# A change to a kernel

A Trainium2 kernel in raw Bass. Each change is traced through the code before it is run; then its result is given, and at the end why.

## The inputs

From the reference program:

~~~python
kernel_name = 'mk_xattn_seq_d1_seqx_r2_5eebc4'
~~~

The reference program's inputs, by name, type and shape:

~~~text
x: float32 [2, 2048, 512]
ctx_768: float32 [2, 77, 384]
mask_BxS2_if1: int32 [2, 77]
L0_xattn_Wq: float32 [512, 4096]
L0_xattn_Wk: float32 [384, 4096]
L0_xattn_Wv: float32 [384, 4096]
L0_xattn_Wo: float32 [4096, 512]
L0_xattn_gamma: float32 [512]
L0_xattn_beta: float32 [512]
~~~

## The kernel

This version passes the check below. Parts that the changes do not touch are left out, as marked.

~~~python
from contextlib import ExitStack
import concourse.bass as bass
from concourse import mybir
F32 = mybir.dt.float32
F32R = mybir.dt.float32r
I32 = mybir.dt.int32
ALU = mybir.AluOpType
ACT = mybir.ActivationFunctionType
AX_X = mybir.AxisListType.X
P = 128
BANK = 512
EPS = 1e-5
DMA_INC = 16
HALF_LOWEST = -3.0e38
PAD_FROM = 96
class Shapes:
    def __init__(self, x_tiles, ctx_t, w_proj, w_out, mask):
        self.tiles = x_tiles.shape[0]
        self.model_t = x_tiles.shape[2]
        self.model = self.model_t * P
        self.ctx_t = ctx_t.shape[1]
        self.toks = ctx_t.shape[2]
# ... lines 23 to 27 left out
        self.half = self.row // 2
        self.key_t = -(-self.row // P)
# ... lines 30 to 33 left out
    def key_rows(self, j):
        return min(P, self.row - j * P)
def transposes_during(s):
    plan, j = [], 0
    for h in range(s.heads + 1):
        ready = []
        while j < s.key_t and j * P + s.key_rows(j) <= s.keys * h:
            ready += [(j, b) for b in range(s.batches)]
            j += 1
        plan.append(ready)
    return plan
def build(nc, x_tiles, x_rows, ctx_t, wk, wq_t, wv, wo, mask, gamma, beta, out):
    s = Shapes(x_tiles, ctx_t, wk, wo, mask)
    T, H, USES = s.tiles, s.heads, 2 * s.heads
    W_RING, XT_RING, X_RING, OUT_RING = 3, 2, 3, 3
    CHUNK = 2
    CHUNKS = T // CHUNK
    WARM_UP = 7
    FULL_PROJ, FULL_OUT = 3, 1
    NPAIRS = T // 2
    A11, A12, A22, S1, S2, S3, S4 = range(7)
    T1, T2, T4, T3 = range(4)
    PRODUCTS, SPLITS, COMBINED = 7, 4, 5
    KT = s.model_t // 2
    T_STEPS = {T1: 3, T2: 5, T4: 7, T3: 10}
    T_PARTS = [(n, b) for n in (T1, T2, T4, T3) for b in range(s.batches)]
# ... lines 60 to 64 left out
    with ExitStack() as stack:
        def sb(name, shape, dt=F32):
            return stack.enter_context(nc.sbuf_tensor(name, shape, dt))
        def sem(name):
            return stack.enter_context(nc.semaphore(name))
        ctx_sb = sb("ctx_sb", [P, s.ctx_t, s.toks])
        with ExitStack() as split:
            ctx_split = split.enter_context(nc.sbuf_tensor("ctx_split", [P, s.ctx_t, 2 * s.toks], F32R))
        t_lo1 = sb("t_lo1", [P, 3, KT, s.half], F32R)
        identity = sb("identity", [P, P])
        gamma_sb = sb("gamma_sb", [P, s.model])
# ... lines 76 to 79 left out
        minus_half = sb("minus_half", [P, 1])
        zeros = sb("zeros", [P, s.model], mybir.dt.bfloat16)
        with ExitStack() as late:
            def lt(name, shape, dt=F32):
                return late.enter_context(nc.sbuf_tensor(name, shape, dt))
# ... lines 85 to 95 left out
        with ExitStack() as raw:
            w_proj_sb = [raw.enter_context(nc.sbuf_tensor(f"w_proj{n}", [P, s.dim_t, s.ctx_t, P], F32))
                         for n in range(W_RING)]
            w_out_sb = [raw.enter_context(nc.sbuf_tensor(f"w_out{n}", [P, s.model_t, s.dim_t, P], F32))
# ... lines 100 to 102 left out
        with ExitStack() as values:
            v_t = [values.enter_context(nc.sbuf_tensor(f"v_t{n}", [P, s.dim_t, s.toks], F32)) for n in range(2)]
        kv_t = [sb(f"kv_t{n}", [P, s.dim_t, 2 * s.toks], F32R) for n in range(2)]
        with ExitStack() as spare:
            t_tmp3 = spare.enter_context(nc.sbuf_tensor("t_tmp3", [P, KT, s.half], F32))
        rest = [sb(f"rest{n}", [P, 2, s.toks]) for n in range(2)]
        with ExitStack() as spare:
            t_tmp4 = [spare.enter_context(nc.sbuf_tensor(f"t_tmp4_{b}", [P, KT, s.half], F32)) for b in range(s.batches)]
# ... lines 111 to 116 left out
        with ExitStack() as early:
            w_proj_hi = [early.enter_context(nc.sbuf_tensor(f"w_proj_hi{n}", [P, s.dim_t, s.ctx_t, P], F32R))
# ... lines 119 to 122 left out
        t_hi, t_lo = [t_hi0, t_hi1], [t_lo0, t_lo1]
        c12 = sb("c12", [P, s.half])
        sb("gap2", [P, 288])
        prob1 = sb("prob1", [P, s.row])
        neg_max = [sb(f"neg_max{n}", [P, H]) for n in range(2)]
        sums = [sb(f"sums{n}", [P, H]) for n in range(2)]
        inv_sums = sb("inv_sums", [P, H])
        stats = sb("stats", [P, 1, 6])
        mean_var = [sb(f"mean_var{n}", [P, 2]) for n in range(2)]
        var_eps0 = sb("var_eps0", [P, 1])
        rstd0 = sb("rstd0", [P, 1])
        with nc.sbuf_tensor("w_out_hi0", [P, s.model_t, s.dim_t, P], F32R) as w_out_hi0, \
                nc.sbuf_tensor("vw_t", [P, s.model_t, s.batches, s.row], F32) as vw_t:
            w_out_hi = [w_out_hi0, w_out_hi1]
        c2 = sb("c2", [P, s.row])
        u2_w2 = sb("u2_w2", [P, 2, s.half])
        u2, w2 = u2_w2[:, 0, :], u2_w2[:, 1, :]
        prob = [sb("prob0", [P, s.row]), prob1]
        assert s.dim_t * s.toks == s.row
        kv_full = prob1[:, :].rearrange("p (m k) -> p m k", m=s.dim_t)
        pt_hi = [sb(f"pt_hi{n}", [P, s.key_t, P], F32R) for n in range(2)]
        pt_lo = [sb(f"pt_lo{n}", [P, s.key_t, P], F32R) for n in range(2)]
        resid = sb("resid", [P, s.model])
        centred = [sb(f"centred{n}", [P, s.model]) for n in range(2)]
        out_sb = [sb(f"out_sb{n}", [P, s.model]) for n in range(OUT_RING)]
        var_eps = [var_eps0, sb("var_eps1", [P, 1])]
        rstd = [rstd0, sb("rstd1", [P, 1])]
        stats_last = sb("stats_last", [P, 2, 6])
        pairs = [stack.enter_context(nc.psum_tensor(f"pair{n}", [P, 2, 512], F32)) for n in range(4)]
        ps_scores = pairs[1::-1]
        bank_a, bank_b = ps_scores[0][:, 0, :], ps_scores[0][:, 1, :]
        bank_d, bank_e = ps_scores[1][:, 0, :], ps_scores[1][:, 1, :]
        ps_pt = pairs[2]
        pt_blocks = ps_pt[:, :, :].rearrange("p a n -> p (a n)")[:, 0:s.key_t * P]\
            .rearrange("p (j q) -> p j q", q=P)
# ... lines 158 to 160 left out
        def ps_vw(h, b):
            return (ps_proj[1] if h < H - 1 else ps_proj[0] if h < H else ps_outp[1])[:, b, :]
# ... lines 163 to 169 left out
        ld_x = [sem(f"ld_x{n}") for n in range(X_RING)]
        stored = [sem(f"stored{n}") for n in range(OUT_RING)]
        stored_last = sem("stored_last")
        pe_proj, pe_outp, pe_vw = sem("pe_proj"), sem("pe_outp"), sem("pe_vw")
        pe_pt, pe_out = sem("pe_pt"), sem("pe_out")
        pe_last, pe_prod = sem("pe_last"), sem("pe_prod")
        act_ctx_hi, act_p_hi, act_o_hi = sem("act_ctx_hi"), sem("act_p_hi"), sem("act_o_hi")
        act_kv_hi, act_a_hi, act_vw_t, act_vw_hi = sem("act_kv_hi"), sem("act_a_hi"), sem("act_vw_t"), sem("act_vw_hi")
        act_exp, act_pt_hi = sem("act_exp"), sem("act_pt_hi")
        act_scaled, act_t_hi, act_xo_hi, act_s1 = sem("act_scaled"), sem("act_t_hi"), sem("act_xo_hi"), sem("act_s1")
        act_exp_a = sem("act_exp_a")
        dve_mask, dve_ctx_lo, dve_o_lo = sem("dve_mask"), sem("dve_ctx_lo"), sem("dve_o_lo")
        dve_kv_lo, dve_rest = sem("dve_kv_lo"), sem("dve_rest")
        dve_a_lo, dve_vw_lo = sem("dve_a_lo"), sem("dve_vw_lo")
        dve_max, dve_inv, dve_prob = sem("dve_max"), sem("dve_inv"), sem("dve_prob")
        dve_pt_lo, dve_resid, dve_stats, dve_mv = sem("dve_pt_lo"), sem("dve_resid"), sem("dve_stats"), sem("dve_mv")
        dve_ve, dve_rows, dve_t, dve_t_lo = sem("dve_ve"), sem("dve_rows"), sem("dve_t"), sem("dve_t_lo")
        dve_comb, dve_half_max = sem("dve_comb"), sem("dve_half_max")
        dve_centred, dve_zero, dve_pad, dve_last = sem("dve_centred"), sem("dve_zero"), sem("dve_pad"), sem("dve_last")
        pool_const, pool_p_lo = sem("pool_const"), sem("pool_p_lo")
        pool_rstd, pool_out = sem("pool_rstd"), sem("pool_out")
        pool_sum, pool_xo_lo = sem("pool_sum"), sem("pool_xo_lo")
        LAST = T - 1
        COLS = s.model // 2
        def last_cols(half):
            return ps_out[:, LAST % 2, 0:COLS] if half == 0 else bank_a[:, 0:COLS]
        def use(n, ring):
            return DMA_INC * (n // ring + 1)
        def first(pair):
            return pair[:, :, 0:s.toks]
        def second(pair):
            return pair[:, :, s.toks:2 * s.toks]
        def by_batch(ap):
            return ap.rearrange("p m (b k) -> p m b k", b=s.batches)
        def head_cols(t, half, h):
            return t[:, 2 * half:2 * half + 2, :, h * s.keys:(h + 1) * s.keys]
        def tile_cols(w, m):
            return w[:, m, :, :]
        def half_cols(w, half):
            return w[:, 2 * half:2 * half + 2, :, :]
        def block_of(chunk, tile, half):
            cols = slice(half * KT * P, (half + 1) * KT * P)
            return xt_in[chunk % XT_RING][:, tile, cols].rearrange("p (k q) -> p k q", q=P)
        def right(a, b, half, cols):
            return a[:, half * KT:(half + 1) * KT, b, cols * s.half:(cols + 1) * s.half]
        def t_at(t, a, n, b):
            return right(a, b, 0, 1) if n == T3 else t[b][:, n, :, :]
        def whole(u):
            return u < FULL_PROJ or u >= H
        def whole_out(u):
            return u < FULL_OUT or u >= H
        def value_of(u):
            return kv_full if u < FULL_OUT else v_t[u % 2][:, :, :]
        def use_w_out(u):
            return use(u - (W_RING if u % W_RING == 0 else 0), W_RING)
        def use_w_proj(u):
            return use(u - (W_RING if u % W_RING < 2 else 0), W_RING)
        def row_of(t):
            return t.rearrange("p a n -> p (a n)")[:, 0:s.row].rearrange("p (k n) -> p k n", k=KT)
        t_tmp = [[row_of(xt_in[0][:, :, :]), prob1[:, :].rearrange("p (k n) -> p k n", k=KT), t_tmp4[0][:, :, :]],
                 [row_of(xt_in[1][:, :, :]), t_tmp3[:, :, :], t_tmp4[1][:, :, :]]]
        T_IN = {T1: 0, T2: 1, T4: 0, T3: 2}
        def right_steps(b):
            x, y, z = t_tmp[b]
            hi = [[right(a_hi, b, half, cols).bitcast(F32) for cols in range(2)] for half in range(2)]
            lo = [[right(a_lo, b, half, cols).bitcast(F32) for cols in range(2)] for half in range(2)]
            return [(y, hi[0][1], hi[0][0], ALU.subtract), (z, y, lo[0][1], ALU.add), (x, z, lo[0][0], ALU.subtract),
                    (z, hi[1][1], x, ALU.subtract), (y, z, lo[1][1], ALU.add),
                    (z, hi[1][0], y, ALU.subtract), (x, z, lo[1][0], ALU.add),
                    (z, hi[1][1], hi[0][1], ALU.subtract), (y, z, lo[1][1], ALU.add), (z, y, lo[0][1], ALU.subtract)]
        t_steps = [right_steps(b) for b in range(s.batches)]
        def steps_of(n):
            return range(T_STEPS[n - 1] if n else 0, T_STEPS[n])
        def t_done(n, b):
            ahead = [part for part in T_PARTS if t_no[part] <= t_no[n, b]]
            return sum(len(steps_of(m)) for m, _ in ahead)
        def batch_of(p):
            return 2 * p // s.per_batch
# ... lines 248 to 253 left out
            def load_xt(c):
                if c < XT_RING:
                    sp.wait_ge(act_t_hi, len(T_PARTS))
                    sp.wait_ge(dve_t_lo, len(T_PARTS))
                else:
                    sp.wait_ge(act_xo_hi, SPLITS * (c - XT_RING + 1))
                    sp.wait_ge(pool_sum, 4 * (c - XT_RING + 1))
                    sp.wait_ge(pool_xo_lo, SPLITS * (c - XT_RING + 1))
                sp.dma_start(xt_in[c % XT_RING][:, :, :], xt_v[:, CHUNK * c:CHUNK * (c + 1), :])\
                  .then_inc(ld_xt[c % XT_RING], DMA_INC)
            def load_x(c):
                if c >= X_RING:
                    sp.wait_ge(dve_resid, CHUNK * (c - X_RING + 1))
                sp.dma_start(x_in[c % X_RING][:, :, :], x_v[:, CHUNK * c:CHUNK * (c + 1), :])\
                  .then_inc(ld_x[c % X_RING], DMA_INC)
            def load_w_proj(u):
                src = (wk, wv)[u // H][u % H]
                if u >= W_RING:
                    sp.wait_ge(pe_proj, 2 * (u - W_RING + 1))
                if u == 0:
                    for m in range(1, s.dim_t, 2):
                        sp.dma_start(tile_cols(w_proj_sb[0], m), tile_cols(src, m)).then_inc(ld_first[m], DMA_INC)
                elif u == 1:
                    for m in range(1, s.dim_t, 2):
                        sp.dma_start(tile_cols(w_proj_sb[1], m), tile_cols(src, m)).then_inc(ld_second[m], DMA_INC)
                else:
                    sp.dma_start(w_proj_sb[u % W_RING][:, :, :, :], src).then_inc(ld_w_proj[u % W_RING], DMA_INC)
            def load_w_out(u):
                src = (wq_t, wo)[u // H][u % H]
                if u >= W_RING:
                    sp.wait_ge(pe_outp, 2 * (u - W_RING + 1))
                if u == 0:
                    for half in range(2):
                        sp.dma_start(half_cols(w_out_sb[0], half), half_cols(src, half)).then_inc(ld_third[half], DMA_INC)
                else:
                    sp.dma_start(w_out_sb[u % W_RING][:, :, :, :], src).then_inc(ld_w_out[u % W_RING], DMA_INC)
# ... lines 290 to 323 left out
        def _(pe):
            def short_product(pair, bank, w_hi, w_lo, moving, m, tiles):
                steps = [(w, n, k) for k in range(tiles) for w, n in ((w_hi, 2 * s.toks), (w_lo, s.toks))]
                steps[-2:] = steps[:-3:-1]
                for at, (w, n, k) in enumerate(steps):
                    mm = pe.matmul(pair[:, bank, 0:n], w[:, m, k, :], moving[:, k, 0:n],
                                   start=(at == 0), stop=(at == len(steps) - 1))
                return mm
            def full_product(pair, bank, w, moving, m, tiles):
                for k in range(tiles):
                    mm = pe.matmul(pair[:, bank, 0:s.toks], w[:, m, k, :], moving[:, k, 0:s.toks],
                                   start=(k == 0), stop=(k == tiles - 1))
                return mm
            def wait_kv(u, half):
                if whole_out(u):
                    pe.wait_ge(act_kv_hi, 2 * u + half + 1)
                else:
                    pe.wait_ge(dve_kv_lo, 2 * (u - FULL_OUT) + half + 1)
# ... lines 342 to 355 left out
            def project(u):
                for m in range(s.dim_t):
                    half = m // 2
                    if m % 2 == 0:
                        pe.wait_ge(act_p_hi, 2 * (u - FULL_PROJ) + half + 1)
                        pe.wait_ge(pool_p_lo, 2 * (u - FULL_PROJ) + half + 1)
                        wait_kv(u - 1, half)
                    mm = short_product(ps_proj[half], m % 2, w_proj_hi[u % 2], w_proj_lo[u % W_RING],
                                       ctx_split, m, s.ctx_t)
                    if m % 2:
                        mm.then_inc(pe_proj, 1)
            def wait_out(u, half):
                if u < H:
                    pe.wait_ge(dve_a_lo, 2 * u + half + 1)
                else:
                    pe.wait_ge(act_vw_t, 2 * (u - H) + half + 1)
# ... lines 372 to 386 left out
            def out_product(u):
                wait_kv(u, 1)
                for m in range(s.model_t):
                    half = m // 2
                    if m % 2 == 0:
                        pe.wait_ge(act_o_hi, 2 * (u - FULL_OUT) + half + 1)
                        pe.wait_ge(dve_o_lo, 2 * (u - FULL_OUT) + half + 1)
                        wait_out(u - 1, half)
                    mm = short_product(ps_outp[half], m % 2, w_out_hi[u % 2], w_out_lo[u % W_RING],
                                       kv_t[u % 2], m, s.dim_t)
                    if m % 2:
                        mm.then_inc(pe_outp, 1)
# ... lines 399 to 412 left out
            def product(p, bank, left, right_hi, right_lo, begin=True):
                hi, lo = xo_hi[p % 2], xo_lo[p % 2]
                passes = [(hi, right_hi), (hi, right_lo), (lo, right_hi)]
                for k in range(KT):
                    for n, (xs, r) in enumerate(passes):
                        mm = pe.matmul(bank[:, 0:s.half], xs[:, left, k, :], r[:, k, :],
                                       start=(begin and k == 0 and n == 0),
                                       stop=(k == KT - 1 and n == len(passes) - 1),
                                       skip_group_check=not begin)
                mm.then_inc(pe_prod, 1)
            def first_products(p):
# ... lines 424 to 430 left out
                else:
                    pe.wait_ge(act_exp_a, p)
                pe.wait_ge(act_xo_hi, SPLITS * p + 1)
                pe.wait_ge(pool_xo_lo, SPLITS * p + 1)
# ... lines 435 to 441 left out
                if p == 0:
                    transpose_vw(H)
                    pe.wait_ge(dve_vw_lo, sum(len(part) for part in plan[:H]))
                product(p, bank_d, S1, t_at(t_hi, a_hi, T1, b), t_at(t_lo, a_lo, T1, b))
            def product_on_a(p):
                b = batch_of(p)
                pe.wait_ge(act_s1, p + 1)
                product(p, bank_a, A12, right(a_hi, b, 1, 0), right(a_lo, b, 1, 0), False)
            def second_products(p):
                b = batch_of(p)
                pe.wait_ge(act_xo_hi, SPLITS * p + 4)
                pe.wait_ge(pool_xo_lo, SPLITS * p + 3)
                pe.wait_ge(dve_comb, COMBINED * p + 1)
                product(p, bank_b, S3, t_at(t_hi, a_hi, T3, b), t_at(t_lo, a_lo, T3, b))
                pe.wait_ge(dve_comb, COMBINED * p + 2)
                product(p, bank_d, S4, right(a_hi, b, 1, 1), right(a_lo, b, 1, 1))
                pe.wait_ge(pool_xo_lo, SPLITS * p + 4)
                pe.wait_ge(dve_comb, COMBINED * p + 3)
                product(p, bank_b, A22, t_at(t_hi, a_hi, T4, b), t_at(t_lo, a_lo, T4, b), False)
            def transpose_prob(i):
                pe.wait_ge(dve_prob, i + 1)
                if i >= 1:
                    pe.wait_ge(dve_pt_lo, i)
                for j in range(s.key_t):
                    rows = s.key_rows(j)
                    mm = pe.transpose(ps_pt[0:rows, j // 4, (j % 4) * P:(j % 4 + 1) * P],
                                      prob[i % 2][:, j * P:j * P + rows], identity[:, :])
                mm.then_inc(pe_pt, 1)
            def out_rows(i):
                b = i // s.per_batch
                pe.wait_ge(dve_pt_lo, i + 1)
                if i >= 2:
                    pe.wait_ge(dve_centred, i - 1)
                hi, lo = pt_hi[i % 2], pt_lo[i % 2]
                passes = [(hi, vw_hi), (hi, vw_lo), (lo, vw_hi)]
                for j in range(s.key_t):
                    for n, (ps, v) in enumerate(passes):
                        mm = pe.matmul(ps_out[:, i % 2, 0:s.model], ps[:, j, :], v[:, b, j, :],
                                       start=(j == 0 and n == 0),
                                       stop=(j == s.key_t - 1 and n == len(passes) - 1))
                mm.then_inc(pe_out, 1)
            def last_out_rows():
                b = LAST // s.per_batch
                pe.wait_ge(dve_pt_lo, LAST + 1)
                pe.wait_ge(dve_centred, LAST - 1)
                pe.wait_ge(act_exp, LAST)
                hi, lo = pt_hi[LAST % 2], pt_lo[LAST % 2]
                passes = [(hi, vw_hi), (hi, vw_lo), (lo, vw_hi)]
                for half in range(2):
                    cols = slice(half * COLS, (half + 1) * COLS)
                    for j in range(s.key_t):
                        for n, (ps, v) in enumerate(passes):
                            mm = pe.matmul(last_cols(half), ps[:, j, :], v[:, b, j, cols],
                                           start=(j == 0 and n == 0),
                                           stop=(j == s.key_t - 1 and n == len(passes) - 1))
                    mm.then_inc(pe_last, 1)
            pe.wait_ge(dve_zero, 1)
            for _ in range(WARM_UP):
                pe.matmul(pairs[3][:, 0, 0:s.model], zeros[:, 0:P], zeros[:, :], start=True, stop=True)
            pe.wait_ge(ld_ctx, DMA_INC)
            project_full(0)
            for u in range(USES):
                if u + 1 < USES and whole(u + 1):
                    project_full(u + 1)
# ... lines 506 to 521 left out
            second_products(1)
            pe.wait_ge(dve_vw_lo, len(groups))
            out_rows(0)
            transpose_prob(1)
# ... lines 526 to 540 left out
        def _(act):
# ... lines 542 to 545 left out
            def round_ctx():
                act.wait_ge(ld_ctx, DMA_INC)
                act.activation(ctx_split[:, :, 0:s.toks], ctx_sb[:, :, :], ACT.Copy).then_inc(act_ctx_hi, 1)
            def round_w_proj(u):
                act.wait_ge(ld_w_proj[u % W_RING], use_w_proj(u))
                if u >= FULL_PROJ + 2:
                    act.wait_ge(pe_proj, 2 * (u - 1))
                for half in range(2):
                    act.activation(half_cols(w_proj_hi[u % 2], half), half_cols(w_proj_sb[u % W_RING], half),
                                   ACT.Copy).then_inc(act_p_hi, 1)
            def round_w_out(u):
                act.wait_ge(ld_w_out[u % W_RING], use_w_out(u))
                if u >= FULL_OUT + 2:
                    act.wait_ge(pe_outp, 2 * (u - 1))
                for half in range(2):
                    act.activation(half_cols(w_out_hi[u % 2], half), half_cols(w_out_sb[u % W_RING], half),
                                   ACT.Copy).then_inc(act_o_hi, 1)
            def round_kv(u):
                if u >= 2:
                    act.wait_ge(pe_outp, 2 * (u - 1))
                to = value_of(u) if whole_out(u) else kv_t[u % 2]
                for half in range(2):
                    act.wait_ge(pe_proj, 2 * u + half + 1)
                    act.activation(to[:, 2 * half:2 * half + 2, 0:s.toks], first(ps_proj[half]),
                                   ACT.Copy, scale=kv_scale[u]).then_inc(act_kv_hi, 1)
            def take_out_product(u, half):
                act.wait_ge(pe_outp, 2 * u + half + 1)
                to, done = (a_hi, act_a_hi) if u < H else (vw_t, act_vw_t)
                act.activation(head_cols(to, half, u % H), by_batch(first(ps_outp[half])), ACT.Copy).then_inc(done, 1)
            def split_vw(h):
                for j, b in plan[h]:
                    rows = s.key_rows(j)
                    act.wait_ge(pe_vw, group_no[j, b] + 1)
                    if rows < P:
                        act.wait_ge(dve_pad, 2 * s.batches)
                    act.activation(vw_hi[0:rows, b, j, :], ps_vw(h, b)[0:rows, 0:s.model], ACT.Copy)\
                       .then_inc(act_vw_hi, 1)
            def exps_first(p):
                i = 2 * p
                act.wait_ge(dve_half_max, p + 1)
                for h in range(H):
                    if h == H // 2:
                        e.then_inc(act_exp_a, 1)
                        act.wait_ge(dve_max, i + 1)
                    at = h % (H // 2) * s.keys
                    src = (bank_a if h < H // 2 else c12)[:, at:at + s.keys]
                    e = act.activation(prob[i % 2][:, h * s.keys:(h + 1) * s.keys], src, ACT.Exp,
                                       bias=neg_max[i % 2][:, h:h + 1], accum_out=sums[i % 2][:, h:h + 1])
                e.then_inc(act_exp, 1)
            def exps_second(p):
                i = 2 * p + 1
                act.wait_ge(dve_max, i + 1)
                for h in range(H):
                    cols = slice(h * s.keys, (h + 1) * s.keys)
                    e = act.activation(prob[i % 2][:, cols], c2[:, cols], ACT.Exp,
                                       bias=neg_max[i % 2][:, h:h + 1], accum_out=sums[i % 2][:, h:h + 1])
                e.then_inc(act_exp, 1)
            def round_t(n, b):
                act.wait_ge(dve_t, t_done(n, b))
                act.activation(t_at(t_hi, a_hi, n, b), t_tmp[b][T_IN[n]], ACT.Copy).then_inc(act_t_hi, 1)
            def round_blocks(p):
                c = p
                act.wait_ge(ld_xt[c % XT_RING], use(c, XT_RING))
                if p >= 2:
                    act.wait_ge(pe_prod, PRODUCTS * (p - 1))
# ... lines 611 to 614 left out
                act.activation(xo_hi[p % 2][:, A11:A12 + 1, :, :],
                               xt_in[c % XT_RING][:, 0, :].rearrange("p (b k q) -> p b k q", b=2, q=P),
                               ACT.Copy).then_inc(act_xo_hi, 1)
                act.activation(xo_hi[p % 2][:, A22, :, :], block_of(c, 1, 1), ACT.Copy).then_inc(act_xo_hi, 1)
            def round_sums(p):
                act.wait_ge(pool_sum, 4 * p + 2)
                act.activation(xo_hi[p % 2][:, S1:S2 + 1, :, :], x_sum[:, 0:2, :, :], ACT.Copy).then_inc(act_xo_hi, 1)
                act.wait_ge(pool_sum, 4 * p + 4)
                act.activation(xo_hi[p % 2][:, S3:S4 + 1, :, :], x_sum[:, 2:4, :, :], ACT.Copy).then_inc(act_xo_hi, 1)
            def copy_s1(p):
                act.wait_ge(pe_prod, PRODUCTS * p + 1)
                if p > 0:
                    act.wait_ge(dve_comb, COMBINED * (p - 1) + 1)
                act.activation(s1[:, :], bank_a[:, 0:s.half], ACT.Copy).then_inc(act_s1, 1)
            def split_pt(i):
                act.wait_ge(pe_pt, i + 1)
                if i >= 2:
                    act.wait_ge(pe_out, i - 1)
                act.activation(pt_hi[i % 2][:, :, :], pt_blocks, ACT.Copy).then_inc(act_pt_hi, 1)
            def scale(i):
                c = centred[i % 2][:, :]
                act.wait_ge(pool_rstd, i + 1)
                act.wait_ge(dve_centred, i + 1)
                act.activation(c, c, ACT.Copy, scale=rstd[i % 2][:, 0:1]).then_inc(act_scaled, 1)
            round_ctx()
            round_kv(0)
            for u in range(USES):
                if u + 1 < USES:
                    round_kv(u + 1)
# ... lines 644 to 680 left out
                    round_blocks(p + 1)
                    round_sums(p + 1)
                split_pt(a - 1)
                exps_first(p)
                scale(a - 3)
                exps_second(p)
            split_pt(T - 2)
            scale(T - 4)
            split_pt(T - 1)
            scale(T - 3)
            scale(T - 2)
            act.wait_ge(dve_last, 2)
            act.dma_start(out[LAST * P:T * P, COLS:s.model], out_sb[LAST % OUT_RING][:, COLS:s.model])\
               .then_inc(stored_last, DMA_INC)
        @block.vector
        def _(dve):
            dve.memset(zeros[:, :], 0.0).then_inc(dve_zero, 1)
            for v in (vw_hi, vw_lo):
                for b in range(s.batches):
                    dve.memset(v[PAD_FROM:P, b, s.key_t - 1, :].bitcast(F32), 0.0).then_inc(dve_pad, 1)
            def split_ctx():
                dve.wait_ge(act_ctx_hi, 1)
                dve.tensor_tensor(ctx_split[:, :, s.toks:2 * s.toks], ctx_sb[:, :, :],
                                  ctx_split[:, :, 0:s.toks].bitcast(F32), ALU.subtract).then_inc(dve_ctx_lo, 1)
            def bias_of_mask():
                dve.wait_ge(ld_mask, DMA_INC)
                dve.tensor_scalar(mask_low[:, :], mask_sb[:, :], 0.0, HALF_LOWEST, ALU.is_equal, ALU.mult)\
                   .then_inc(dve_mask, 1)
            def split_w_out(u):
                for half in range(2):
                    dve.wait_ge(act_o_hi, 2 * (u - FULL_OUT) + half + 1)
                    dve.tensor_tensor(half_cols(w_out_lo[u % W_RING], half), half_cols(w_out_sb[u % W_RING], half),
                                      half_cols(w_out_hi[u % 2], half).bitcast(F32), ALU.subtract)\
                       .then_inc(dve_o_lo, 1)
            rests = [0]
            def next_rest():
                rests[0] += 1
                return rest[rests[0] % 2]
            def split_kv(u):
                for half in range(2):
                    tiles = kv_t[u % 2][:, 2 * half:2 * half + 2, :]
                    dve.wait_ge(act_kv_hi, 2 * u + half + 1)
                    if whole(u):
                        dve.scalar_tensor_tensor(out=tiles[:, :, s.toks:2 * s.toks], in0=first(ps_proj[half]),
                                                 scalar=kv_scale[u], in1=tiles[:, :, 0:s.toks].bitcast(F32),
                                                 op0=ALU.mult, op1=ALU.subtract).then_inc(dve_kv_lo, 1)
                        continue
                    r = next_rest()
                    dve.scalar_tensor_tensor(out=r[:, :, :], in0=first(ps_proj[half]), scalar=kv_scale[u],
                                             in1=tiles[:, :, 0:s.toks].bitcast(F32), op0=ALU.mult,
                                             op1=ALU.subtract).then_inc(dve_rest, 1)
                    dve.wait_ge(dve_rest, rests[0])
                    dve.scalar_tensor_tensor(out=tiles[:, :, s.toks:2 * s.toks], in0=second(ps_proj[half]),
                                             scalar=kv_scale[u], in1=r[:, :, :], op0=ALU.mult, op1=ALU.add)\
                       .then_inc(dve_kv_lo, 1)
            def take_out_product(u, half):
                pair = ps_outp[half]
                if u < FULL_OUT:
                    dve.wait_ge(act_a_hi, 2 * u + half + 1)
                    dve.tensor_tensor(head_cols(a_lo, half, u), by_batch(first(pair)),
                                      head_cols(a_hi, half, u).bitcast(F32), ALU.subtract).then_inc(dve_a_lo, 1)
                else:
                    r = by_batch(next_rest()[:, :, :])
# ... lines 744 to 749 left out
            def split_vw(h):
                for j, b in plan[h]:
                    rows = s.key_rows(j)
                    dve.wait_ge(act_vw_hi, group_no[j, b] + 1)
                    if rows < P:
                        dve.wait_ge(dve_pad, 2 * s.batches)
                    dve.tensor_tensor(vw_lo[0:rows, b, j, :], ps_vw(h, b)[0:rows, 0:s.model],
                                      vw_hi[0:rows, b, j, :].bitcast(F32), ALU.subtract).then_inc(dve_vw_lo, 1)
            def rows_for_mask():
                dve.wait_ge(pe_outp, 2 * (USES - 1))
                dve.wait_ge(pool_const, 2)
                dve.tensor_tensor(two_ones[:, :], identity[:, 0:1].to_broadcast([P, P]),
                                  identity[:, 1:2].to_broadcast([P, P]), ALU.add).then_inc(dve_rows, 1)
                dve.wait_ge(dve_mask, 1)
                for b in range(s.batches):
                    low = mask_low[:, b * s.keys:(b + 1) * s.keys].unsqueeze(1).to_broadcast([P, H // 2, s.keys])
                    dve.tensor_scalar(mask_rows[:, b, :].rearrange("p (h k) -> p h k", h=H // 2), low, 1.0, None,
                                      ALU.mult).then_inc(dve_rows, 1)
# ... lines 768 to 781 left out
            def split_t(n, b):
                dve.wait_ge(act_t_hi, t_no[n, b])
                dve.tensor_tensor(t_at(t_lo, a_lo, n, b), t_tmp[b][T_IN[n]],
                                  t_at(t_hi, a_hi, n, b).bitcast(F32), ALU.subtract).then_inc(dve_t_lo, 1)
            def combine_first(p):
                add_u2(p)
                add_w2(p)
            def add_u2(p):
                dve.wait_ge(pe_prod, PRODUCTS * p + 2)
                dve.wait_ge(act_s1, p + 1)
                if p > 0:
                    dve.wait_ge(dve_comb, COMBINED * p)
                dve.tensor_tensor(u2, bank_b[:, 0:s.half], s1[:, :], ALU.add).then_inc(dve_comb, 1)
            def add_w2(p):
                dve.wait_ge(pe_prod, PRODUCTS * p + 3)
                dve.wait_ge(dve_comb, COMBINED * p + 1)
                dve.tensor_tensor(w2, bank_d[:, 0:s.half], u2, ALU.add).then_inc(dve_comb, 1)
            def combine_c22(p):
                dve.wait_ge(pe_prod, PRODUCTS * p + 5)
                dve.wait_ge(dve_comb, COMBINED * p + 2)
                if p > 0:
                    dve.wait_ge(act_exp, 2 * p)
                dve.tensor_tensor(c2[:, s.half:s.row], bank_b[:, 0:s.half], w2, ALU.add).then_inc(dve_comb, 1)
            def max_of(to, src, heads):
                return dve.tensor_reduce(to, src.rearrange("p (h k) -> p h k", h=heads), AX_X, ALU.max, negate=True)
            def max_c11(p):
                a = 2 * p
                dve.wait_ge(pe_prod, PRODUCTS * p + 4)
                if p > 0:
                    dve.wait_ge(act_exp, a - 1)
                max_of(neg_max[a % 2][:, 0:H // 2], bank_a[:, 0:s.half], H // 2).then_inc(dve_half_max, 1)
            def combine_c12(p):
                a = 2 * p
                dve.wait_ge(pe_prod, PRODUCTS * p + 6)
                dve.tensor_tensor(c12[:, :], bank_d[:, 0:s.half], w2, ALU.add).then_inc(dve_comb, 1)
                dve.wait_ge(dve_comb, COMBINED * p + 4)
                max_of(neg_max[a % 2][:, H // 2:H], c12[:, :], H // 2).then_inc(dve_max, 1)
            def combine_c21(p):
                a = 2 * p
                dve.wait_ge(pe_prod, PRODUCTS * p + 7)
                dve.tensor_tensor(c2[:, 0:s.half], bank_b[:, 0:s.half], u2, ALU.add).then_inc(dve_comb, 1)
                dve.wait_ge(dve_comb, COMBINED * p + 5)
                dve.wait_ge(act_exp, a)
                max_of(neg_max[(a + 1) % 2][:, :], c2[:, :], H).then_inc(dve_max, 1)
            def normalise(i):
                inv = bank_e[:, 0:H]
                dve.wait_ge(act_exp, i + 1)
                if i > 0:
                    dve.wait_ge(dve_prob, i)
                dve.reciprocal(inv, sums[i % 2][:, :]).then_inc(dve_inv, 1)
                dve.wait_ge(dve_inv, i + 1)
                by_head = prob[i % 2][:, :].rearrange("p (h k) -> p h k", h=H)
                dve.tensor_tensor(by_head, by_head, inv.unsqueeze(2).to_broadcast([P, H, s.keys]),
                                  ALU.mult).then_inc(dve_prob, 1)
            def split_pt(i):
                dve.wait_ge(act_pt_hi, i + 1)
                dve.tensor_tensor(pt_lo[i % 2][:, :, :], pt_blocks, pt_hi[i % 2][:, :, :].bitcast(F32),
                                  ALU.subtract).then_inc(dve_pt_lo, 1)
            def residual(i):
                c = i // CHUNK
                dve.wait_ge(pe_out, i + 1)
                dve.wait_ge(ld_x[c % X_RING], use(c, X_RING))
                dve.wait_ge(dve_centred, i)
                if i == 0:
                    dve.wait_ge(ld_gamma, DMA_INC)
                y = ps_out[:, i % 2, 0:s.model]
                dve.tensor_tensor(y, ps_out[:, i % 2, 0:s.model], x_in[c % X_RING][:, i % CHUNK, :], ALU.add)\
                   .then_inc(dve_resid, 1)
            def layer_norm(i):
                moments(i)
                centre(i, ps_out[:, i % 2, 0:s.model])
            def moments(i):
                y = ps_out[:, i % 2, 0:s.model]
                dve.wait_ge(dve_resid, i + 1)
                dve.bn_stats(stats[:, 0, :], y).then_inc(dve_stats, 1)
                dve.wait_ge(dve_stats, i + 1)
                mv = mean_var[i % 2]
                dve.bn_aggr(mv[:, :], stats[:, 0, :]).then_inc(dve_mv, 1)
                add_eps(i)
            def add_eps(i):
                mv = mean_var[i % 2]
                dve.wait_ge(dve_mv, i + 1)
                if i >= 2:
                    dve.wait_ge(pool_rstd, i - 1)
                dve.tensor_scalar(var_eps[i % 2][:, :], mv[:, 1:2], EPS, None, ALU.add).then_inc(dve_ve, 1)
            def centre(i, y):
                mv = mean_var[i % 2]
                if 2 <= i < LAST:
                    dve.wait_ge(pool_out, i - 1)
                elif i == LAST:
                    dve.wait_ge(pool_out, LAST - 1)
                dve.scalar_tensor_tensor(out=centred[i % 2][:, :], in0=y, scalar=mv[:, 0:1], in1=gamma_sb[:, :],
                                         op0=ALU.subtract, op1=ALU.mult).then_inc(dve_centred, 1)
            def last_residual():
                c = LAST // CHUNK
                dve.wait_ge(ld_x[c % X_RING], use(c, X_RING))
                dve.wait_ge(dve_centred, LAST)
                for half in range(2):
                    cols = slice(half * COLS, (half + 1) * COLS)
                    dve.wait_ge(pe_last, half + 1)
                    dve.tensor_tensor(resid[:, cols], last_cols(half), x_in[c % X_RING][:, LAST % CHUNK, cols], ALU.add)\
                       .then_inc(dve_resid, 1)
                    dve.wait_ge(dve_resid, LAST + half + 1)
                    dve.bn_stats(stats_last[:, half, :], resid[:, cols]).then_inc(dve_stats, 1)
                dve.wait_ge(dve_stats, LAST + 2)
                dve.bn_aggr(mean_var[LAST % 2][:, :], stats_last[:, :, :]).then_inc(dve_mv, 1)
                add_eps(LAST)
                centre(LAST, resid[:, :])
                dve.wait_ge(pool_rstd, T)
                dve.wait_ge(dve_centred, T)
                last = LAST % OUT_RING
                dve.wait_ge(stored[last], DMA_INC * (LAST // OUT_RING))
                for half in range(2):
                    cols = slice(half * COLS, (half + 1) * COLS)
                    dve.scalar_tensor_tensor(out=out_sb[last][:, cols], in0=centred[LAST % 2][:, cols],
                                             scalar=rstd[LAST % 2][:, 0:1], in1=beta_sb[:, cols], op0=ALU.mult,
                                             op1=ALU.add).then_inc(dve_last, 1)
            split_ctx()
            bias_of_mask()
            for u in range(USES):
                if u + 1 < H:
                    split_kv(u + 1)
                if u < H:
# ... lines 905 to 959 left out
                if p == NPAIRS - 1:
                    normalise(a + 1)
                    split_pt(a)
                centre(a - 2, ps_out[:, (a - 2) % 2, 0:s.model])
            residual(T - 3)
            layer_norm(T - 3)
            split_pt(T - 1)
            residual(T - 2)
            layer_norm(T - 2)
            last_residual()
        @block.gpsimd
        def _(pool):
            pool.memset(minus_half[:, :], -0.5)
            pool.memset(identity[:, :], 0.0).then_inc(pool_const, 1)
            pool.wait_ge(pool_const, 1)
            pool.affine_select(out=identity[:, :], in_=identity[:, :], compare_op=ALU.not_equal, fill=1.0, base=0,
                               pattern=[[-1, P]], channel_multiplier=1).then_inc(pool_const, 1)
            pool.wait_ge(pool_const, 2)
            def inverse_deviation(i):
                pool.wait_ge(dve_ve, i + 1)
                if i >= 2:
                    pool.wait_ge(act_scaled, i - 1)
                pool.tensor_tensor(rstd[i % 2][:, :], var_eps[i % 2][:, :], minus_half[:, :], ALU.pow).then_inc(pool_rstd, 1)
            def shift(i):
                pool.wait_ge(act_scaled, i + 1)
                if i >= OUT_RING:
                    pool.wait_ge(stored[i % OUT_RING], DMA_INC * (i // OUT_RING))
                pool.tensor_tensor(out_sb[i % OUT_RING][:, :], centred[i % 2][:, :], beta_sb[:, :], ALU.add)\
                    .then_inc(pool_out, 1)
            def block_sums(p):
                c = p
                a11, a12 = block_of(c, 0, 0), block_of(c, 0, 1)
                a21, a22 = block_of(c, 1, 0), block_of(c, 1, 1)
                sum1, sum2, sum3, sum4 = [x_sum[:, n, :, :] for n in range(4)]
                pool.wait_ge(ld_xt[c % XT_RING], use(c, XT_RING))
                if p == 0:
                    pool.wait_ge(pe_proj, 2 * (USES - 2))
                else:
                    pool.wait_ge(act_xo_hi, SPLITS * p)
                    pool.wait_ge(pool_xo_lo, SPLITS * p)
                pool.tensor_tensor(sum1, a21, a22, ALU.add).then_inc(pool_sum, 1)
                pool.wait_ge(pool_sum, 4 * p + 1)
                pool.tensor_tensor(sum2, sum1, a11, ALU.subtract).then_inc(pool_sum, 1)
                pool.tensor_tensor(sum3, a11, a21, ALU.subtract).then_inc(pool_sum, 1)
                pool.wait_ge(pool_sum, 4 * p + 2)
                pool.tensor_tensor(sum4, a12, sum2, ALU.subtract).then_inc(pool_sum, 1)
            def split_block(p, block, count, rounded):
                c = p
# ... lines 1008 to 1017 left out
                pool.tensor_tensor(xo_lo[p % 2][:, blocks, :, :], src, xo_hi[p % 2][:, blocks, :, :].bitcast(F32),
                                   ALU.subtract).then_inc(pool_xo_lo, 1)
            def split_sums(p, block, rounded):
                pool.wait_ge(act_xo_hi, SPLITS * p + rounded)
                blocks, at = slice(block, block + 2), block - S1
                pool.tensor_tensor(xo_lo[p % 2][:, blocks, :, :], x_sum[:, at:at + 2, :, :],
                                   xo_hi[p % 2][:, blocks, :, :].bitcast(F32), ALU.subtract).then_inc(pool_xo_lo, 1)
            for u in range(FULL_PROJ, H):
                for half in range(2):
# ... lines 1027 to 1058 left out
def kernel(x, ctx_768, mask_BxS2_if1, L0_xattn_Wq, L0_xattn_Wk, L0_xattn_Wv, L0_xattn_Wo, L0_xattn_gamma,
# ... lines 1060 to 1063 left out
    batches, queries, model = x.shape
# ... lines 1065 to 1068 left out
    def by_partition(w):
        w = np.asarray(w)
        return w.reshape(w.shape[0] // P, P, heads, dim // P, P).transpose(2, 1, 3, 0, 4)
    def tall(w):
        w = np.asarray(w)
        return w.reshape(heads, dim // P, P, w.shape[1] // P, P).transpose(0, 2, 3, 1, 4)
# ... lines 1075 to 1088 left out
    aps = {n: nc.dram_tensor(n, a.shape, mybir.dt.from_np(a.dtype), kind="ExternalInput").ap()
           for n, a in arrays.items()}
    out = nc.dram_tensor("out", (batches * queries, model), F32, kind="ExternalOutput").ap()
# ... lines 1092 to 1095 left out
~~~

## The check

Each version is built for the chip and then run in the instruction-level simulator with its race detector on. The run must end, and the outputs must be finite and agree with the reference within bounds. A version can fail by a data race, a semaphore race, a deadlock, NaN or inf, wrong values, a read of memory that it has not written, or a refusal by the build. The simulator fills memory that was never written with NaN and refuses most reads of bytes that still belong to an earlier tile. The race detector takes semaphore waits and drains, with what follows from them, as order. Queue order serves between TensorE's matmuls and transposes, except in the row-tile case below; on another engine it does not order a compute instruction's write after an earlier compute instruction's read, whatever the distance. It also counts as data races, when nothing orders them, two engines on one PSUM bank and 32-partition quadrant, reads included; two matmuls from different row tiles of one tiling mode into one bank and quadrant; and two Pool instructions in which different Q7 cores both read or both write the same 16 partitions, the cores being counted from each operand's start partition. A wait on an engine's compute instruction covers its earlier compute instructions. Most reads of SBUF or PSUM bytes last written under another tensor's name are refused, padding included.

## Change 1, to the kernel above

~~~diff
--- before.py
+++ after.py
@@ -129,7 +129,7 @@
         inv_sums = sb("inv_sums", [P, H])
         stats = sb("stats", [P, 1, 6])
         mean_var = [sb(f"mean_var{n}", [P, 2]) for n in range(2)]
-        var_eps0 = sb("var_eps0", [P, 1])
+        sb("gap4", [P, 1])
         rstd0 = sb("rstd0", [P, 1])
         with nc.sbuf_tensor("w_out_hi0", [P, s.model_t, s.dim_t, P], F32R) as w_out_hi0, \
                 nc.sbuf_tensor("vw_t", [P, s.model_t, s.batches, s.row], F32) as vw_t:
@@ -142,10 +142,10 @@
         kv_full = prob1[:, :].rearrange("p (m k) -> p m k", m=s.dim_t)
         pt_hi = [sb(f"pt_hi{n}", [P, s.key_t, P], F32R) for n in range(2)]
         pt_lo = [sb(f"pt_lo{n}", [P, s.key_t, P], F32R) for n in range(2)]
-        resid = sb("resid", [P, s.model])
+        sb("gap3", [P, s.model])
         centred = [sb(f"centred{n}", [P, s.model]) for n in range(2)]
         out_sb = [sb(f"out_sb{n}", [P, s.model]) for n in range(OUT_RING)]
-        var_eps = [var_eps0, sb("var_eps1", [P, 1])]
+        sb("gap5", [P, 1])
         rstd = [rstd0, sb("rstd1", [P, 1])]
         stats_last = sb("stats_last", [P, 2, 6])
         pairs = [stack.enter_context(nc.psum_tensor(f"pair{n}", [P, 2, 512], F32)) for n in range(4)]
@@ -177,13 +177,13 @@
         act_kv_hi, act_a_hi, act_vw_t, act_vw_hi = sem("act_kv_hi"), sem("act_a_hi"), sem("act_vw_t"), sem("act_vw_hi")
         act_exp, act_pt_hi = sem("act_exp"), sem("act_pt_hi")
         act_scaled, act_t_hi, act_xo_hi, act_s1 = sem("act_scaled"), sem("act_t_hi"), sem("act_xo_hi"), sem("act_s1")
-        act_exp_a = sem("act_exp_a")
+        act_exp_a, act_x = sem("act_exp_a"), sem("act_x")
         dve_mask, dve_ctx_lo, dve_o_lo = sem("dve_mask"), sem("dve_ctx_lo"), sem("dve_o_lo")
         dve_kv_lo, dve_rest = sem("dve_kv_lo"), sem("dve_rest")
         dve_a_lo, dve_vw_lo = sem("dve_a_lo"), sem("dve_vw_lo")
         dve_max, dve_inv, dve_prob = sem("dve_max"), sem("dve_inv"), sem("dve_prob")
         dve_pt_lo, dve_resid, dve_stats, dve_mv = sem("dve_pt_lo"), sem("dve_resid"), sem("dve_stats"), sem("dve_mv")
-        dve_ve, dve_rows, dve_t, dve_t_lo = sem("dve_ve"), sem("dve_rows"), sem("dve_t"), sem("dve_t_lo")
+        dve_rows, dve_t, dve_t_lo = sem("dve_rows"), sem("dve_t"), sem("dve_t_lo")
         dve_comb, dve_half_max = sem("dve_comb"), sem("dve_half_max")
         dve_centred, dve_zero, dve_pad, dve_last = sem("dve_centred"), sem("dve_zero"), sem("dve_pad"), sem("dve_last")
         pool_const, pool_p_lo = sem("pool_const"), sem("pool_p_lo")
@@ -483,17 +483,15 @@
             def last_out_rows():
                 b = LAST // s.per_batch
                 pe.wait_ge(dve_pt_lo, LAST + 1)
-                pe.wait_ge(dve_centred, LAST - 1)
-                pe.wait_ge(act_exp, LAST)
                 hi, lo = pt_hi[LAST % 2], pt_lo[LAST % 2]
                 passes = [(hi, vw_hi), (hi, vw_lo), (lo, vw_hi)]
                 for half in range(2):
                     cols = slice(half * COLS, (half + 1) * COLS)
+                    pe.wait_ge(act_x, half + 1)
                     for j in range(s.key_t):
                         for n, (ps, v) in enumerate(passes):
-                            mm = pe.matmul(last_cols(half), ps[:, j, :], v[:, b, j, cols],
-                                           start=(j == 0 and n == 0),
-                                           stop=(j == s.key_t - 1 and n == len(passes) - 1))
+                            mm = pe.matmul(last_cols(half), ps[:, j, :], v[:, b, j, cols], start=False,
+                                           stop=(j == s.key_t - 1 and n == len(passes) - 1), skip_group_check=True)
                     mm.then_inc(pe_last, 1)
             pe.wait_ge(dve_zero, 1)
             for _ in range(WARM_UP):
@@ -631,6 +629,14 @@
                 if i >= 2:
                     act.wait_ge(pe_out, i - 1)
                 act.activation(pt_hi[i % 2][:, :, :], pt_blocks, ACT.Copy).then_inc(act_pt_hi, 1)
+            def last_x():
+                c = LAST // CHUNK
+                act.wait_ge(ld_x[c % X_RING], use(c, X_RING))
+                act.wait_ge(dve_centred, LAST - 1)
+                act.wait_ge(act_exp, LAST)
+                for half in range(2):
+                    act.activation(last_cols(half), x_in[c % X_RING][:, LAST % CHUNK, half * COLS:(half + 1) * COLS],
+                                   ACT.Copy).then_inc(act_x, 1)
             def scale(i):
                 c = centred[i % 2][:, :]
                 act.wait_ge(pool_rstd, i + 1)
@@ -687,6 +693,7 @@
             split_pt(T - 2)
             scale(T - 4)
             split_pt(T - 1)
+            last_x()
             scale(T - 3)
             scale(T - 2)
             act.wait_ge(dve_last, 2)
@@ -856,43 +863,36 @@
                 dve.bn_stats(stats[:, 0, :], y).then_inc(dve_stats, 1)
                 dve.wait_ge(dve_stats, i + 1)
                 mv = mean_var[i % 2]
+                if i >= 2:
+                    dve.wait_ge(pool_rstd, i - 1)
                 dve.bn_aggr(mv[:, :], stats[:, 0, :]).then_inc(dve_mv, 1)
-                add_eps(i)
-            def add_eps(i):
+            def centre(i, y):
                 mv = mean_var[i % 2]
                 dve.wait_ge(dve_mv, i + 1)
                 if i >= 2:
-                    dve.wait_ge(pool_rstd, i - 1)
-                dve.tensor_scalar(var_eps[i % 2][:, :], mv[:, 1:2], EPS, None, ALU.add).then_inc(dve_ve, 1)
-            def centre(i, y):
-                mv = mean_var[i % 2]
-                if 2 <= i < LAST:
                     dve.wait_ge(pool_out, i - 1)
-                elif i == LAST:
-                    dve.wait_ge(pool_out, LAST - 1)
                 dve.scalar_tensor_tensor(out=centred[i % 2][:, :], in0=y, scalar=mv[:, 0:1], in1=gamma_sb[:, :],
                                          op0=ALU.subtract, op1=ALU.mult).then_inc(dve_centred, 1)
-            def last_residual():
-                c = LAST // CHUNK
-                dve.wait_ge(ld_x[c % X_RING], use(c, X_RING))
-                dve.wait_ge(dve_centred, LAST)
+            def last_rows():
+                mv = mean_var[LAST % 2]
+                halves = [slice(half * COLS, (half + 1) * COLS) for half in range(2)]
                 for half in range(2):
-                    cols = slice(half * COLS, (half + 1) * COLS)
                     dve.wait_ge(pe_last, half + 1)
-                    dve.tensor_tensor(resid[:, cols], last_cols(half), x_in[c % X_RING][:, LAST % CHUNK, cols], ALU.add)\
-                       .then_inc(dve_resid, 1)
-                    dve.wait_ge(dve_resid, LAST + half + 1)
-                    dve.bn_stats(stats_last[:, half, :], resid[:, cols]).then_inc(dve_stats, 1)
+                    dve.bn_stats(stats_last[:, half, :], last_cols(half)).then_inc(dve_stats, 1)
                 dve.wait_ge(dve_stats, LAST + 2)
-                dve.bn_aggr(mean_var[LAST % 2][:, :], stats_last[:, :, :]).then_inc(dve_mv, 1)
-                add_eps(LAST)
-                centre(LAST, resid[:, :])
+                dve.wait_ge(pool_rstd, LAST - 1)
+                dve.bn_aggr(mv[:, :], stats_last[:, :, :]).then_inc(dve_mv, 1)
+                dve.wait_ge(dve_mv, T)
+                dve.wait_ge(pool_out, LAST - 1)
+                for half, cols in enumerate(halves):
+                    dve.scalar_tensor_tensor(out=centred[LAST % 2][:, cols], in0=last_cols(half), scalar=mv[:, 0:1],
+                                             in1=gamma_sb[:, cols], op0=ALU.subtract, op1=ALU.mult)\
+                       .then_inc(dve_centred, 1)
                 dve.wait_ge(pool_rstd, T)
-                dve.wait_ge(dve_centred, T)
                 last = LAST % OUT_RING
                 dve.wait_ge(stored[last], DMA_INC * (LAST // OUT_RING))
-                for half in range(2):
-                    cols = slice(half * COLS, (half + 1) * COLS)
+                for half, cols in enumerate(halves):
+                    dve.wait_ge(dve_centred, T + half)
                     dve.scalar_tensor_tensor(out=out_sb[last][:, cols], in0=centred[LAST % 2][:, cols],
                                              scalar=rstd[LAST % 2][:, 0:1], in1=beta_sb[:, cols], op0=ALU.mult,
                                              op1=ALU.add).then_inc(dve_last, 1)
@@ -966,7 +966,7 @@
             split_pt(T - 1)
             residual(T - 2)
             layer_norm(T - 2)
-            last_residual()
+            last_rows()
         @block.gpsimd
         def _(pool):
             pool.memset(minus_half[:, :], -0.5)
@@ -976,10 +976,12 @@
                                pattern=[[-1, P]], channel_multiplier=1).then_inc(pool_const, 1)
             pool.wait_ge(pool_const, 2)
             def inverse_deviation(i):
-                pool.wait_ge(dve_ve, i + 1)
+                pool.wait_ge(dve_mv, i + 1)
                 if i >= 2:
                     pool.wait_ge(act_scaled, i - 1)
-                pool.tensor_tensor(rstd[i % 2][:, :], var_eps[i % 2][:, :], minus_half[:, :], ALU.pow).then_inc(pool_rstd, 1)
+                pool.scalar_tensor_tensor(out=rstd[i % 2][:, :], in0=mean_var[i % 2][:, 1:2], scalar=EPS,
+                                          in1=minus_half[:, :], op0=ALU.add, op1=ALU.pow)\
+                    .then_inc(pool_rstd, 1)
             def shift(i):
                 pool.wait_ge(act_scaled, i + 1)
                 if i >= OUT_RING:
~~~

### Trace

1. The hunks, in order.
 - Allocation: `var_eps0`, `resid` and `var_eps1` become unnamed-use `gap4`, `gap3`, `gap5` of the same shapes.
 - Semaphores: `act_x` is new and `dve_ve` goes.
 - PE `last_out_rows`: the waits on `dve_centred` and `act_exp` go, a wait on `act_x` comes per half, and every matmul is `start=False`.
 - ACT: `last_x` is new. It copies x into `last_cols(0)` and `last_cols(1)` (`ps_out[:, LAST % 2]` and `bank_a`), and is called after `split_pt(T - 1)`.
 - DVE `moments`/`centre`: `add_eps` goes, the `pool_rstd` wait moves before `bn_aggr`, and `centre` waits on `dve_mv`.
 - DVE `last_rows` replaces `last_residual`: statistics and centring come straight from PSUM, in halves.
 - Pool `inverse_deviation`: waits on `dve_mv`, and one `scalar_tensor_tensor` does add and pow from `mean_var`.

2. Allocation. The three fillers have the sizes of what they replace, so no address moves and there is no growth. Does a printed line still read `resid`, `var_eps` or `dve_ve`? Every printed use (`add_eps`, `last_residual`, `inverse_deviation`) is rewritten. Nothing reads the fillers.

3. Accumulation with `start=False`. The Trainium skill's PSUM page says that ScalarE writes neither set nor clear the written bits, and a matmul without `first_mm` adds where the bit is set and overwrites where it is clear. Seeding with x is therefore right only if every seeded column has its bit set. Which matmul last set them?
 - Half 0, `ps_out[:, LAST % 2, 0:COLS]`: T is a multiple of CHUNK = 2, so LAST is odd and this is bank 1 of `ps_out`. `out_rows(T - 3)` has the same parity. Its first matmul has `start=(j == 0 and n == 0)` and writes columns `0:s.model` from a `[P, P]` stationary block, so all four quadrants and all columns below `s.model` have bits set. `out_rows(T - 2)` starts in bank 0. The zero region is one 2 KiB bank, so it leaves bank 1 alone.
 - Half 1, `bank_a[:, 0:COLS]`: the last printed PE writes are `product(p, bank_a, A12, ..., False)` over `bank[:, 0:s.half]`, on 128 output partitions. Any matmul write sets bits. Is `COLS <= s.half`?

4. Shapes for that question. `model_t` is handled as two halves of two tiles, and `KT = s.model_t // 2` halves a block, so model_t is 4, model is 512 and COLS is 256. `t_tmp` has two entries, so batches is 2. `dim_t` is likewise taken as halves of two tiles, hence 4; `assert s.dim_t * s.toks == s.row` gives row = 4·2·keys = 8·keys, so H is 8 and half = 4·keys. Thus half ≥ 256 needs keys ≥ 64. `PAD_FROM = 96` asks that row mod 128 be at least 96 (or key rows would be cleared to no purpose). The lines giving keys are left out; keys = 77 would give row 616, last block 104 rows and half 308, which fits every printed bound (pair columns 2·154 = 308). The old code also kept 256 columns in `bank_a`, but that alone says nothing about bits. With 308 the bits of columns 0..255 are set. Shapes with keys below 64 remain a small doubt.

5. Does something clear `bank_a`'s bits between its last product and the tail? `second_products` writes `bank_b` and `bank_d`, `transpose_prob` writes `ps_pt`, and `out_rows` writes `ps_out`. None is `bank_a`. The bits stand, so PSUM holds x plus the product. `skip_group_check=True` is the form `product` already uses with `begin=False`.

6. Are ACT's writes ordered after earlier users of the banks?
 - `act.wait_ge(dve_centred, LAST - 1)` is T − 2, so `centre(T - 3)` is done; residual, bn_stats and centring of bank 1 precede it on DVE, and `out_rows(T - 3)` precedes them through `pe_out`.
 - `act.wait_ge(act_exp, LAST)` is T − 1: `exps_first(NPAIRS - 1)` is i = T − 2 and raises the count to T − 1, so ACT's own reads of `bank_a` have finished. That function waited `dve_half_max`, so `max_c11` has read, and it had waited `pe_prod >= 7p + 4`, so the product on A has landed.
 - `bank_b` is another bank, so no collision arises from `combine_c21`.
 The PE waits that were removed are thus carried by `act_x`.

7. PE against ACT and DVE in the tail. Half 0 waits `act_x >= 1`, then accumulates in ps_out bank 1 while ACT may write `bank_a`. Half 1 waits `act_x >= 2`. DVE reads half 0 after `pe_last >= 1`, while PE is on `bank_a`. Separate banks each time.

8. Source of `last_x`. `ld_x[c % X_RING] >= use(c, X_RING)` is the final chunk's load, and no later chunk reuses the slot. DVE `residual(T - 2)` reads the same slot from SBUF: two reads. Does the smaller `dve_resid` total starve `load_x`? It waits at most 2·(CHUNKS − 3) = T − 6, and T − 1 arrive.

9. Deadlock. ACT now stops at `last_x` until `centre(T - 3)`. That needs `pool_out >= T - 4`, i.e. `shift(T - 5)`, which needs `scale(T - 5)`. The last loop trip has a = T − 2 and calls `scale(a - 3)` = `scale(T - 5)`, before `last_x`. `layer_norm(T - 3)` stands before DVE's `split_pt(T - 1)`, and `residual(T - 3)` needs only `pe_out` T − 2, which ACT's `split_pt(T - 1)` itself has already waited for. `layer_norm(T - 2)` needs `pool_out` T − 3, `scale(T - 4)`, also before `last_x`. No cycle.

10. DVE buffers after losing `add_eps`. Single `stats`: may `bn_stats(i)` overwrite what `bn_aggr(i - 1)` still reads? `residual(i)` waits `dve_centred >= i`, i.e. `centre(i - 1)`, which waited `dve_mv >= i`; `bn_stats(i)` waits on that residual. Closed. `mean_var[i % 2]`: Pool's read for i − 2 closes by `pool_rstd >= i - 1`, at the new place before `bn_aggr`; DVE's `centre(i - 2)` closes by the same `dve_centred` chain. For i = 0, 1 there is no earlier reader.

11. `last_rows` counts. `dve_stats` has T − 1 from `moments`, then two: T + 1 = LAST + 2. `dve_mv` reaches T. The `mean_var[1]` overwrite waits `pool_rstd >= LAST - 1` = T − 2, `inverse_deviation(T - 3)`; `centre(T - 3)` was covered by `residual(T - 2)`. `centred[1]` waits `pool_out >= T - 2`, `shift(T - 3)`, which follows `scale(T - 3)`. `dve_centred` becomes T and T + 1; the output halves wait exactly `T + half`. `scale(T - 2)` waits T − 1, met before. `stats_last` is fully written, both halves, before its aggregate.

12. Pool. `pool.wait_ge(dve_mv, i + 1)` orders the read of `mean_var`, and `minus_half` is Pool's own early memset on the same partitions, followed by a waited `pool_const`. Output `rstd` keeps its `act_scaled` wait. All operands are SBUF at partition 0, so each core stays on its own 16 partitions. The value is (var + EPS)^(−0.5), as before. The Trainium skill does not list this fused form for GpSimd; add and pow were both in use (`ALU.pow` on Pool), so refusal is only a modest risk. PSUM operands in `bn_stats` and centring are one per DVE instruction, which is allowed.

13. Weighing. The riskiest access is the accumulation onto ACT-written `bank_a`; it closes on `bank[:, 0:s.half]` having set the bits and on `act.wait_ge(act_exp, LAST)` ordering the seed. Leftover doubts are the width of `s.half` and the Pool operation's acceptance. No fault was found on any printed line, so a pass is forecast.

Verdict before the run: it passes the check (chance of passing: 86 in 100).

### Result

The version was refused by the build.

~~~text
ValueError: I-5022: Engine Pool is invalid for TensorScalarPtr instruction. Must be DVE. A scalar_tensor_tensor runs only on the Vector engine (DVE), and the compiler refuses the program. Use nc.vector.scalar_tensor_tensor
  line 1094, in kernel: build(nc, out=out, **aps)
  line 970, in build: @block.gpsimd
  line 1042, in _: inverse_deviation(a - 4)
  line 982, in inverse_deviation: pool.scalar_tensor_tensor(out=rstd[i % 2][:, :], in0=mean_var[i % 2][:, 1:2], scalar=EPS,
~~~

## Trying a fix

Step 12 already names the doubt: the fused form's acceptance on GpSimd. I-5022 confirms it: `inverse_deviation(a - 4)` builds `pool.scalar_tensor_tensor`, a TensorScalarPtr that must be on DVE. Pool needs add and pow as `tensor_tensor`, with EPS put into `rstd` first and a wait between steps.

~~~diff
--- before.py
+++ after.py
@@ -188,5 +188,5 @@
         dve_centred, dve_zero, dve_pad, dve_last = sem("dve_centred"), sem("dve_zero"), sem("dve_pad"), sem("dve_last")
         pool_const, pool_p_lo = sem("pool_const"), sem("pool_p_lo")
-        pool_rstd, pool_out = sem("pool_rstd"), sem("pool_out")
+        pool_rstd, pool_out, pool_eps = sem("pool_rstd"), sem("pool_out"), sem("pool_eps")
         pool_sum, pool_xo_lo = sem("pool_sum"), sem("pool_xo_lo")
         LAST = T - 1
@@ -980,7 +980,10 @@
                 if i >= 2:
                     pool.wait_ge(act_scaled, i - 1)
-                pool.scalar_tensor_tensor(out=rstd[i % 2][:, :], in0=mean_var[i % 2][:, 1:2], scalar=EPS,
-                                          in1=minus_half[:, :], op0=ALU.add, op1=ALU.pow)\
-                    .then_inc(pool_rstd, 1)
+                r = rstd[i % 2][:, :]
+                pool.memset(r, EPS).then_inc(pool_eps, 1)
+                pool.wait_ge(pool_eps, 2 * i + 1)
+                pool.tensor_tensor(r, mean_var[i % 2][:, 1:2], r, ALU.add).then_inc(pool_eps, 1)
+                pool.wait_ge(pool_eps, 2 * i + 2)
+                pool.tensor_tensor(r, r, minus_half[:, :], ALU.pow).then_inc(pool_rstd, 1)
             def shift(i):
                 pool.wait_ge(act_scaled, i + 1)
~~~

Pool now issues only `memset` and `tensor_tensor`, both already accepted there. The `dve_mv` and `act_scaled` waits protect the first write of `rstd`; `pool_eps` reaches 2i + 1 and 2i + 2, ordering the in-place steps. No SBUF is added, only one semaphore. The counts likely hold, since the left-out calls should run in ascending order. The refusal may still hide a fault in the PSUM seeding, so a pass is likely rather than certain. Chance of passing: 84 in 100.

The patched version passed the check.

The run confirms the cause: without the fused form the build accepts `inverse_deviation`, and the patched version passes the check; it was not run on a chip. The patch cures the fault, and keeps the add of EPS on Pool. One fused instruction becomes three, with two waits. "Pool now issues only `memset` and `tensor_tensor`" holds for `inverse_deviation` alone: Pool also issues `affine_select`. The ascending order of left-out calls was a guess. The message rules out `scalar_tensor_tensor` on Pool and names no form that Pool needs; two `tensor_tensor` steps were one choice.

## Why change 1 failed

The rule comes from the build's message: the form of an instruction has to exist on the engine that issues it, whatever its ALU operations. Operands, partitions and semaphores play no part in this refusal. Before the change the add of `EPS` was a `tensor_scalar` on DVE and the power a `tensor_tensor` on Pool, two accepted forms.

On a chip. The build refuses this version, so no program exists and nothing reaches a chip.

On a chip. The build refuses this version, so no program exists and nothing reaches a chip.

The trace in hindsight. Step 12 went wrong in its weighing. It doubted the fused form, then reasoned "add and pow were both in use (`ALU.pow` on Pool), so refusal is only a modest risk". An ALU operation allowed in Pool's `tensor_tensor` does not make `scalar_tensor_tensor` legal there. In the printed code of the earlier kernel every `scalar_tensor_tensor` is issued on `dve`, while the printed Pool calls, waits apart, are `memset`, `affine_select` and `tensor_tensor`. A new instruction form on an engine was the plain warning, though the exact rule is in the message. Step 13 carried the weighing on: it left the Pool operation among the leftover doubts and forecast a pass, although the refused call stands on a printed line.

The patched version keeps the accumulation onto x seeded by ACT and passes, so the doubt in step 13 about that seeding did not come true.

Two smaller slips: step 4 explained `PAD_FROM = 96` by needless clearing, but a last block of fewer than 96 rows would leave rows before `PAD_FROM` unpadded. Step 9 said `residual(T - 3)` needs only `pe_out`, though it also waits on `ld_x` and `dve_centred`.

To carry over. When a change gives an engine an instruction form that it did not issue before, check that the form itself, not just its ALU operations, exists on that engine; a `scalar_tensor_tensor` on Pool is refused by the build.
